# A change to a kernel

A Trainium2 kernel in raw Bass. Each change is traced through the code before it is run; then its result is given, and at the end why.

## The inputs

The reference program's inputs, by name, type and shape:

~~~text
x: float32 [2, 256, 128]
ctx_768: float32 [2, 512, 96]
L0_xattn_Wq: float32 [128, 1024]
L0_xattn_Wk: float32 [96, 1024]
L0_xattn_Wv: float32 [96, 1024]
L0_xattn_Wout: float32 [1024, 128]
L0_xattn_bout: float32 [128]
L0_ffn_Wg: float32 [128, 8]
L0_ffn_bg: float32 [8]
L0_ffn_We: float32 [8, 128, 128]
L0_ffn_be: float32 [8, 128]
L1_xattn_Wq: float32 [128, 128]
L1_xattn_bq: float32 [128]
L1_xattn_Wk: float32 [96, 128]
L1_xattn_bk: float32 [128]
L1_xattn_Wv: float32 [96, 128]
L1_xattn_bv: float32 [128]
L1_ffn_Wg: float32 [8, 128]
L1_ffn_W1: float32 [8, 512, 128]
L1_ffn_b1: float32 [8, 512]
L1_ffn_Wo: float32 [128, 256]
L1_ffn_bo: float32 [128]
L2_xattn_W_d2v: float32 [128, 96]
L2_xattn_b_d2v: float32 [128]
L2_xattn_W_img: float32 [128, 128]
L2_xattn_b_img: float32 [128]
L2_xattn_W_txt: float32 [128, 128]
L2_xattn_b_txt: float32 [128]
L2_xattn_W_att0: float32 [64, 128]
L2_xattn_b_att0: float32 [64]
L2_xattn_W_att1: float32 [64, 128]
L2_xattn_b_att1: float32 [64]
L2_xattn_W_f1: float32 [512, 256]
L2_xattn_b_f1: float32 [512]
L2_xattn_W_f2: float32 [128, 512]
L2_xattn_b_f2: float32 [128]
L2_ffn_sim_matrix: float32 [128, 16]
L2_ffn_gates: float32 [16]
L2_ffn_q_proj: float32 [16, 128, 128]
L2_ffn_k_proj: float32 [16, 128, 128]
L2_ffn_v_proj: float32 [16, 128, 128]
L2_ffn_o_proj: float32 [16, 128, 128]
L3_xattn_Wq: float32 [128, 128]
L3_xattn_bq: float32 [128]
L3_xattn_Wkv: float32 [256, 96]
L3_xattn_bkv: float32 [256]
L3_xattn_Wo: float32 [128, 128]
L3_xattn_bo: float32 [128]
L3_ffn_Wr: float32 [128, 8]
L3_ffn_W1: float32 [8, 128, 512]
L3_ffn_W3: float32 [8, 128, 512]
L3_ffn_W2: float32 [8, 512, 128]
~~~

## The kernel

This version passes the check below. Parts that the changes do not touch are left out, as marked.

~~~python
from contextlib import ExitStack
import concourse.bass as bass
from concourse import mybir
F32 = mybir.dt.float32
BF16 = mybir.dt.bfloat16
ALU = mybir.AluOpType
ACT = mybir.ActivationFunctionType
X = mybir.AxisListType.X
RMAX = bass.bass_isa.ReduceOp.max
P = 128
B = 2
D = 128
C = 96
N = 512
T = N // P
M = 1024
MT = M // P
KB = M // B
BIG = 3.0e38
ROUND = 12582912.0
class Chain:
    def __init__(self, engine, semaphore):
        self.engine, self.semaphore = engine, semaphore
# ... lines 24 to 39 left out
def build(nc, i, out):
    with ExitStack() as ctx:
        def sb(name, shape, dt=F32):
            return ctx.enter_context(nc.sbuf_tensor(name, shape, dt))
        def sem(name):
            return ctx.enter_context(nc.semaphore(name))
        PS = ctx.enter_context(nc.psum_tensor("PS", [P, 8, 512], F32))
        def bank(b):
            return PS[:, b, :]
# ... lines 49 to 53 left out
        ident = sb("ident", [P, P])
# ... lines 55 to 89 left out
        def const_pool(pool):
            nc.gpsimd.memset(ident[:], 0.0).then_inc(ident_done, 1)
# ... lines 92 to 96 left out
            nc.gpsimd.tensor_copy(identb[:], ident[:]).then_inc(ident_done, 1)
        LN_BANK = 7
        def ln_dve(dve, link, n):
# ... lines 100 to 111 left out
            for t in range(T):
                nc.vector.tensor_scalar(xn[:, t, cols], x[:, t, cols], moments[:, t, 0:1], rstd[:, t:t + 1],
                                        ALU.subtract, ALU.mult).then_inc(ln_rows, 1)
# ... lines 115 to 118 left out
        def warm_pe(b, count):
            for _ in range(count):
                nc.tensor.matmul(bank(b), identb[:], pick5[:, 0:4, :], start=True, stop=True)
# ... lines 122 to 151 left out
        row_sum = sb("row_sum", [P, T])
        row_inv = sb("row_inv", [P, T])
# ... lines 154 to 174 left out
        def fold_turn_pe(pe, w, rows, banks, heads=FOLD_HEADS):
            for half in range(2):
                for h in heads[half]:
                    q = h % 4
                    ins = nc.tensor.transpose(bank(banks[half])[:, q * P:q * P + rows], w[:, h * D:(h + 1) * D],
                                              ident[0:rows, 0:rows])
                ins.then_inc(fold_turned, 1)
        def fold_first_pe(pe):
            pe.wait_ge(ident_done, 3)
            pe.wait_ge(l0_first_loaded, 16 * 2)
            nc.tensor.transpose(bank(2)[:, 0:P], wq[:, 0:D], ident[:])
            nc.tensor.transpose(bank(2)[:, P:P + C], wk[:, 0:D], ident[0:C, 0:C]).then_inc(fold_turned, 1)
# ... lines 187 to 189 left out
            for half in range(2):
                for q in range(4):
                    ins = nc.tensor.transpose(bank(half)[0:C, q * P:(q + 1) * P], ctx_rows[:, 4 * half + q, :], ident[:])
# ... lines 193 to 252 left out
        def l0_turn_pe(pe, h, t):
            pe.wait_ge(l0_probs, T * h + (t + 1))
            for half, free in ((0, l0_free_a), (1, l0_free_b)):
                pe.wait_ge(free, T * h + (t + 1))
                for q in range(4):
                    k = 4 * half + q
                    ins = nc.tensor.transpose(bank(4 + half)[:, q * P:(q + 1) * P],
                                              probs[:, t % 2, k * P:(k + 1) * P], ident[:])
# ... lines 261 to 322 left out
        def l0_max_dve(dve, link, h, t):
# ... lines 324 to 326 left out
            nc.vector.tensor_scalar(neg_max[:, t:t + 1], row_max[:, t:t + 1], -S0, None, ALU.mult).then_inc(l0_negmax, 1)
# ... lines 328 to 330 left out
        def l0_head_dve(dve, link, h, last):
# ... lines 332 to 345 left out
            link(nc.vector.reciprocal(row_inv[:], row_sum[:]))
# ... lines 347 to 353 left out
            for t in range(T):
                ins = nc.vector.scalar_tensor_tensor(out=x[:, t, :], in0=quarters(6)[:, t, :], scalar=row_inv[:, t:t + 1],
                                                     in1=x[:, t, :], op0=ALU.mult, op1=ALU.add)
# ... lines 357 to 377 left out
        def l0_exp_act(act, h, t):
            act.wait_ge(l0_negmax, T * h + (t + 1))
            nc.scalar.activation(probs[:, t % 2, :].rearrange("p (b k) -> p b k", b=2), PS[:, 2 * (t % 2):2 * (t % 2) + 2, :],
                                 ACT.Exp, bias=neg_max[:, t:t + 1], scale=S0,
                                 accum_out=row_sum[:, t:t + 1]).then_inc(l0_probs, 1)
# ... lines 383 to 431 left out
        logits = sb("logits", [P, T, 16])
# ... lines 433 to 436 left out
        comb = sb("comb", [P, T, 16])
        total = sb("total", [P, T])
# ... lines 439 to 448 left out
        def top_dve(link, values, E):
            for t in range(T):
                ins = nc.vector.max(top8[:, t, :], values[:, t, 0:E])
            link(ins)
        def top2_dve(link, values, E):
            link(nc.vector.tensor_copy(top_keys[:, :, 0:2], top8[:, :, 0:2]))
            for t in range(T):
                ins = nc.vector.match_replace(left[:, t, 0:E], top_keys[:, t, :], values[:, t, 0:E], NO_KEY)
            link(ins)
        def shift_dve(link, values, E):
            nc.vector.tensor_tensor(shifted[:, :, 0:E], values[:, :, 0:E], top8[:, :, 0:1].broadcast_to([P, T, E]), ALU.subtract).then_inc(gate_shifted, 1)
# ... lines 460 to 462 left out
        def weights_dve(link, E, eps_of_all=0.0, eps=0.0, among=None):
            if among is None:
                link(nc.vector.scalar_tensor_tensor(out=comb[:, :, 0:E], in0=left[:, :, 0:E], scalar=NO_KEY, in1=gate[:, :, 0:E],
                                                    op0=ALU.is_equal, op1=ALU.mult))
            else:
                link(nc.vector.tensor_tensor(comb[:, :, 0:E], gate[:, :, 0:E], among[:, :, 0:E], ALU.mult))
            link(nc.vector.tensor_reduce(total[:], comb[:, :, 0:E], X, ALU.add))
            if eps_of_all:
                link(nc.vector.tensor_reduce(total2[:], gate[:, :, 0:E], X, ALU.add))
                link(nc.vector.scalar_tensor_tensor(out=total[:], in0=total2[:], scalar=eps_of_all, in1=total[:],
                                                    op0=ALU.mult, op1=ALU.add))
            if eps:
                link(nc.vector.tensor_scalar(total[:], total[:], eps, None, ALU.add))
            link(nc.vector.reciprocal(total[:], total[:]))
            link(nc.vector.tensor_tensor(comb[:, :, 0:E], comb[:, :, 0:E], wide(total[:], E), ALU.mult))
# ... lines 478 to 495 left out
        def l1_centre_pool(pool, link):
            pool.wait_ge(early_loaded, 16 * 16)
            nc.gpsimd.tensor_copy(we_first[:], we[:, :, 0])
            link(nc.gpsimd.tensor_tensor(wg1[:], wg1[:], wg1_row[:], ALU.subtract))
            nc.gpsimd.tensor_copy(wg1[0:1, :], bg1[0:1, :])
            link(nc.gpsimd.tensor_tensor(we[:], we[:], wide(we_first[:], D), ALU.subtract))
            nc.gpsimd.tensor_copy(we[:, :, 0], be1_cols[:]).then_inc(l1_centred, 1)
        def l1_prepare_pe(pe):
            pe.wait_ge(early_loaded, 16 * 16)
            pe.wait_ge(l1_centred, 1)
            for half in range(2):
                for q in range(4):
                    ins = nc.tensor.transpose(bank(half)[:, q * P:(q + 1) * P], we[:, 4 * half + q, :], ident[:])
# ... lines 509 to 525 left out
        def l1_dve(dve, link):
            dve.wait_ge(constants, 1)
            dve.wait_ge(router_logits, 1)
            scores = bank(6)[:, 0:T * E1].rearrange("p (t e) -> p t e", t=T)
            top_dve(link, scores, E1)
            shift_dve(link, scores, E1)
            top2_dve(link, scores, E1)
# ... lines 533 to 535 left out
            for pair in range(2):
                dve.wait_ge(l1_y, 4 * pair + 2)
                for e in range(4):
                    for t, half, b in L1_ORDER[4 * pair:4 * pair + 2]:
                        ins = nc.vector.scalar_tensor_tensor(out=x[:, t, :], in0=quarters(b)[:, e, :], scalar=comb[:, t, e:e + 1],
                                                             in1=x[:, t, :], op0=ALU.mult, op1=ALU.add)
# ... lines 542 to 546 left out
        def l1_act(act):
            act.wait_ge(l1_comb, 1)
            for pair in range(2):
                for t, half, b in L1_ORDER[4 * pair + 2:4 * pair + 4]:
                    act.wait_ge(l1_y, 4 * pair + 3 + t % 2)
                    for q in range(4):
                        ins = nc.scalar.activation(weighted1[:, t, q, :], quarters(b)[:, q, :], ACT.Copy,
                                                   scale=comb[:, t, 4 + q:5 + q])
# ... lines 555 to 573 left out
        att = place(0, [P, T, KB])
        attT = place(2048, [P, T, KB]).rearrange("p t (k q) -> p t k q", q=P)
# ... lines 576 to 582 left out
        att_exp = sem("att_exp")
        att_ready = sem("att_ready")
# ... lines 585 to 611 left out
        def att_scores_pe(pe, n, qT, kT, keys):
            for t in range(T):
                b = t // 2
                nc.tensor.matmul(bank(t)[:, 0:keys], qT[:, t * P:(t + 1) * P], kT[:, b * keys:(b + 1) * keys],
                                 start=True, stop=True).then_inc(att_scores, 1)
        def att_turn_pe(pe, n, t, keys, ready, count):
            pe.wait_ge(ready, count + t + 1)
            if T * n + t >= 2:
                pe.wait_ge(att_copied[t % 2], 2 * n + t // 2)
            for k in range(keys // P):
                ins = nc.tensor.transpose(bank(4 + t % 2)[:, k * P:(k + 1) * P], att[:, t, k * P:(k + 1) * P], ident[:])
            ins.then_inc(att_turned, 1)
        def att_out_pe(pe, n, t, keys, v):
            pe.wait_ge(att_copied[t % 2], 2 * n + t // 2 + 1)
            K = keys // P
            for k in range(K):
                ins = nc.tensor.matmul(bank(6)[:, t * P:(t + 1) * P], attT[:, t, k, :], v[:, K * (t // 2) + k, :],
                                       start=(k == 0), stop=(k == K - 1))
            ins.then_inc(att_out, 1)
        def att_max_dve(dve, link, n, t, keys, scale):
            dve.wait_ge(att_scores, T * n + t + 1)
            link(nc.vector.tensor_reduce(row_max[:, t:t + 1], bank(t)[:, 0:keys], X, ALU.max))
            nc.vector.tensor_scalar(neg_max[:, t:t + 1], row_max[:, t:t + 1], -scale, None, ALU.mult).then_inc(att_negmax, 1)
# ... lines 635 to 642 stand in the diff
        def l2_pe(pe):
            pe.wait_ge(ln_xT, 3)
            nc.tensor.matmul(bank(6), wq2[:], xT[:], start=True, stop=True).then_inc(l2_query_ps, 1)
            pe.wait_ge(l2_keyT, 2)
            pe.wait_ge(l2_value, 2)
            pe.wait_ge(l2_query, 1)
            att_scores_pe(pe, 0, queryT, keyT, KB)
            for t in range(T):
                att_turn_pe(pe, 0, t, KB, att_exp, 0)
                if t >= 1:
                    att_out_pe(pe, 0, t - 1, KB, value)
            att_out_pe(pe, 0, T - 1, KB, value)
        def l2_act(act):
            act.wait_ge(l2_query_ps, 1)
            nc.scalar.activation(queryT[:], bank(6), ACT.Identity, bias=bq2[:]).then_inc(l2_query, 1)
            att_exp_act(act, 0, KB, S2)
            for t in (0, 2):
                att_copy(act, act_copy, 0, t, KB)
        def l2_dve(dve, link):
            for t in range(T):
                att_max_dve(dve, link, 0, t, KB, S2)
            for t in (1, 3):
                att_copy(dve, nc.vector.tensor_copy, 0, t, KB)
            link(nc.vector.reciprocal(row_inv[:], row_sum[:]))
            dve.wait_ge(att_out, T)
            for t in range(T):
                nc.vector.scalar_tensor_tensor(out=x[:, t, :], in0=quarters(6)[:, t, :], scalar=row_inv[:, t:t + 1],
                                               in1=x[:, t, :], op0=ALU.mult, op1=ALU.add).then_inc(x_updated, 1)
        E3 = 8
        H3 = 256
        room2 = sb("room2", [P, 8192])
        w1 = room2[:, 0:4096].rearrange("p (e c d) -> p e c d", e=E3, c=4)
        w1T = room2[:, 4096:8192].rearrange("p (e h) -> p e h", e=E3)
        wg3 = sb("wg3", [E3, D])
        wg3T = sb("wg3T", [P, E3])
        wo3 = sb("wo3", [P, H3])
        wo3T = sb("wo3T", [P, 2, D])
        bo3 = sb("bo3", [P, D])
        b1_cols = sb("b1_cols", [P, E3, 4])
        w1_first = sb("w1_first", [P, E3, 4])
        wg3_first = sb("wg3_first", [E3, 1])
# ... lines 684 to 698 left out
        def l3_centre_pool(pool, link):
# ... lines 700 to 702 left out
            nc.gpsimd.tensor_scalar(wg3[:], wg3[:], wg3_first[:], None, ALU.subtract)
            for e in range(E3):
                ins = nc.gpsimd.tensor_tensor(w1[:, e, :, :], w1[:, e, :, :], wide(w1_first[:, e, :], D), ALU.subtract)
# ... lines 706 to 710 left out
        def l3_prepare_pe(pe):
            pe.wait_ge(early_loaded, 16 * 16)
            pe.wait_ge(l3_ones, 2)
            nc.tensor.transpose(bank(4)[:, 0:E3], wg3[:], ident[0:E3, 0:E3])
            for k in range(2):
                ins = nc.tensor.transpose(bank(4)[:, (k + 1) * P:(k + 2) * P], wo3[:, k * P:(k + 1) * P], ident[:])
            ins.then_inc(l3_w_turned, 1)
        def l3_w1_pe(pe, e, b):
            for c in range(4):
                ins = nc.tensor.transpose(bank(b)[:, c * P:(c + 1) * P], w1[:, e, c, :], ident[:])
# ... lines 721 to 727 left out
        def l3_last_w1_pe(pe):
            for e in range(4, E3):
                l3_w1_pe(pe, e, e % 4)
        def l3_prepare_act(act):
            act.wait_ge(l3_w_turned, 5)
            act_copy(wg3T[:], bank(4)[:, 0:E3]).then_inc(l3_w, 1)
# ... lines 734 to 738 left out
        def l3_pe(pe):
            pe.wait_ge(ln_xT, 4)
            pe.wait_ge(l3_w, 6)
            for t in range(T):
                ins = nc.tensor.matmul(bank(6)[:, t * E3:(t + 1) * E3], xT[:, t * P:(t + 1) * P], wg3T[:], start=True, stop=True)
            ins.then_inc(router_logits, 1)
            pe.wait_ge(l3_w, 2 + E3)
            for e in range(E3):
                for t in range(T):
# ... lines 748 to 758 stand in the diff
                    ins = nc.tensor.matmul(bank(6)[:, t * P:(t + 1) * P], mixedT[:, k, t * P:(t + 1) * P], wo3T[:, k, :],
                                           start=(k == 0), stop=(k == 1))
            ins.then_inc(l3_out, 1)
        def l3_act(act):
            for e in range(E3):
                for t in range(T):
                    act.wait_ge(l3_hidden, T * e + (t + 1))
                    nc.scalar.activation(sig[:, t, :], bank(t)[:, H3:2 * H3], ACT.Sigmoid).then_inc(l3_sig, 1)
            for k in range(2):
                act.wait_ge(l3_turned, k + 1)
                act_copy(mixedT[:, k, :], bank(4 + k)).then_inc(l3_mixedT, 1)
        def l3_dve(dve, link):
# ... lines 771 to 787 stand in the diff
                        dve.wait_ge(l3_sig, T * e + (t + 1))
                        nc.vector.tensor_tensor(gated[:, t, :], bank(t)[:, 0:H3], sig[:, t, :], ALU.mult).then_inc(l3_used, 1)
                    if t >= 1:
                        u = t - 1
                        dve.wait_ge(l3_used, T * e + (u + 1))
# ... lines 793 to 798 stand in the diff
                nc.vector.tensor_tensor(x[:, t, :], x[:, t, :], quarters(6)[:, t, :], ALU.add).then_inc(x_updated, 1)
        S4 = float(D) ** -0.5
        F4 = 512
        D2V, IMG, TXT, ATT0, ATT1, FF1, FF2 = range(7)
        wd4 = sb("wd4", [P, C])
        wi4 = sb("wi4", [P, D])
        wt4 = sb("wt4", [P, D])
# ... lines 806 to 813 left out
        bf14 = sb("bf14", [P, 4])
# ... lines 815 to 830 left out
        ones = sb("ones", [P, P])
# ... lines 832 to 834 left out
        part_max = sb("part_max", [P, 8])
        chunk_max = sb("chunk_max", [P, 4])
        whole_max = sb("whole_max", [P, 8])
        i_scale = sb("i_scale", [P, 8])
        i_inv = sb("i_inv", [P, 8])
        both = sb("both", [P, 8])
        rounded = place(4096, [P, 4 * N])
        ints = sb("ints", [P, 4 * N], BF16)
# ... lines 843 to 847 left out
        hid4 = place(6144, [P, 4, N])
# ... lines 849 to 855 left out
        l4_part_max = sem("l4_part_max")
        l4_whole_max = sem("l4_whole_max")
        l4_ints = sem("l4_ints")
        l4_both = sem("l4_both")
        l4_ps = sem("l4_ps")
        l4_feat = sem("l4_feat")
# ... lines 862 to 864 left out
        l4_ints_last = sem("l4_ints_last")
        def l4_const_pool():
# ... lines 867 to 869 left out
            nc.gpsimd.memset(part_max[:], 0.0)
            nc.gpsimd.memset(ones[:], 1.0).then_inc(constants, 1)
        def ternary(link, w, q, j, rows, size):
            link(nc.vector.tensor_scalar(below[0:rows, 0:size], w, w_below[0:rows, j:j + 1], None, ALU.is_lt))
            link(nc.vector.scalar_tensor_tensor(out=q, in0=w, scalar=w_above[0:rows, j:j + 1], in1=below[0:rows, 0:size],
                                                op0=ALU.is_gt, op1=ALU.subtract))
        def l4_sums_dve(weights):
            for w, j in weights:
                axis = mybir.AxisListType.XY if w is wf14 else X
                ins = nc.vector.tensor_reduce(abs_sum[:, j:j + 1], w[:], axis, ALU.add, apply_absolute_value=True)
            return ins
        def l4_early_dve(dve, link, h, window):
            step = (h, window) if isinstance(h, int) else None
            if step == (3, 1):
                dve.wait_ge(l4_loaded, 16 * 17)
                dve.wait_ge(constants, 2)
                abs_max_dve(0, ctxT[:], rows=C)
                l4_sums_dve(((wd4, D2V), (wi4, IMG), (wt4, TXT)))
            elif step == (3, 2):
                l4_sums_dve(((wf24, FF2), (wf14, FF1)))
                nc.vector.tensor_reduce(abs_sum[0:64, ATT0:ATT1 + 1], wa4[:], X, ALU.add, apply_absolute_value=True).then_inc(l4_sums, 1)
            elif step == (4, 0):
                dve.wait_ge(l4_sums_ps, 1)
                link(nc.vector.tensor_tensor(w_scale[:], bank(7)[:, 0:7], one_over[:], ALU.mult))
                dve.sem_inc(l4_ternary, 1)
                link(nc.vector.tensor_scalar(w_scale[:], w_scale[:], 1e-5, None, ALU.max))
                link(nc.vector.tensor_scalar(w_above[:], w_scale[:], 0.5, None, ALU.mult))
                link(nc.vector.tensor_scalar(w_below[:], w_scale[:], -0.5, None, ALU.mult))
# ... lines 898 to 912 left out
            elif step == (6, 1):
                dve.wait_ge(l4_feat, 2)
                abs_max_dve(1, ctx_feat[:])
# ... lines 916 to 918 left out
            elif step == (7, 1):
                dve.wait_ge(l4_feat, 4)
                abs_max_dve(2, ctx_feat[:])
                link(nc.vector.tensor_reduce(cat[:, N:N + B], ctx_feat[:].rearrange("p (b k) -> p b k", b=B), X, ALU.add))
                link(nc.vector.tensor_scalar(cat[:, N:N + B], cat[:, N:N + B], 1.0 / KB, None, ALU.mult))
            elif step == (7, 2):
                scale_dve(dve, link, 2, ATT0)
                nc.vector.tensor_tensor(both[:, 6:7], i_scale[:, 2:3], w_scale[:, ATT1:ATT1 + 1], ALU.mult).then_inc(l4_both, 1)
                ints_dve(link, 2, ctx_feat[:], M, work=rounded_ctx)
        def l4_early_pe(pe, h, point):
            step = (h, point) if isinstance(h, int) else None
            if step == (4, 0):
                pe.wait_ge(l4_sums, 1)
                nc.tensor.matmul(bank(7)[:, 0:7], ones[:], abs_sum[:], start=True, stop=True).then_inc(l4_sums_ps, 1)
# ... lines 933 to 947 left out
            elif step == (6, 2):
                pe.wait_ge(l4_feat, 2)
            elif step in ((6, 0), (6, 1), (7, 0), (7, 1)):
                n = 2 * (h - 6) + point
                w, rows = ((tdT, C), (tiT, P))[n // 2]
                pe.wait_ge(l4_ints, n // 2 + 1)
                if n > 0:
                    pe.wait_ge(l4_feat, n)
                half = n % 2
                nc.tensor.matmul(bank(7), w[:], ints[0:rows, half * 512:(half + 1) * 512], start=True, stop=True).then_inc(l4_ps, 1)
        def l4_early_act(act, h, point):
# ... lines 959 to 968 left out
            elif step in ((6, 0), (6, 1), (7, 0), (7, 1)):
                n = 2 * (h - 6) + point
                act.wait_ge(l4_ps, n + 1)
                act.wait_ge(l4_both, n // 2 + 1)
                half = n % 2
                nc.scalar.activation(ctx_feat[:, half * 512:(half + 1) * 512], bank(7), ACT.Identity,
                                     bias=(bd4, bi4)[n // 2][:], scale=both[:, n // 2:n // 2 + 1]).then_inc(l4_feat, 1)
        def scale_dve(dve, link, n, weight, both_now=True):
            dve.wait_ge(l4_whole_max, n + 1 if n < 3 else 2 * n - 1)
            whole = whole_max[:, n:n + 1] if n < 3 else bank(1)[:, 0:1]
            link(nc.vector.tensor_scalar(i_scale[:, n:n + 1], whole, 1e-8, 1.0 / 127.0, ALU.max, ALU.mult))
            link(nc.vector.reciprocal(i_inv[:, n:n + 1], i_scale[:, n:n + 1]))
            if both_now:
                both_dve(n, weight)
        def both_dve(n, weight):
            nc.vector.tensor_tensor(both[:, n:n + 1], i_scale[:, n:n + 1], w_scale[:, weight:weight + 1], ALU.mult).then_inc(l4_both, 1)
        def ints_dve(link, n, src, size, rows=P, work=None, at_word=0):
# ... lines 986 to 1000 stand in the diff
        def whole_max_pe(pe, n):
            pe.wait_ge(l4_part_max, 2 * n - 2)
            nc.tensor.transpose(bank(0)[0:1, 0:P], part_max[:, n:n + 1], ident[:]).then_inc(l4_whole_max, 1)
            pe.wait_ge(l4_part_max, 2 * n - 1)
            nc.tensor.matmul(bank(1)[:, 0:1], ones[0:1, :], most4[0:1, n:n + 1], start=True, stop=True).then_inc(l4_whole_max, 1)
        def whole_max_dve(dve, n):
            dve.wait_ge(l4_whole_max, 2 * n - 2)
            nc.vector.tensor_reduce(most4[0:1, n:n + 1], bank(0)[0:1, 0:P], X, ALU.max).then_inc(l4_part_max, 1)
        def whole_max_pool(pool, n):
            pool.wait_ge(l4_part_max, n + 1)
            nc.gpsimd.partition_all_reduce(whole_max[:, n:n + 1], part_max[:, n:n + 1], P, RMAX).then_inc(l4_whole_max, 1)
        def l4_ctx_dve(dve):
            for l in range(2):
                dve.wait_ge(l4_ps, 7 + l)
                for copy in range(2):
                    nc.vector.scalar_tensor_tensor(
                        out=value4[:, l, :, 64 * copy:64 * (copy + 1)], in0=bank(4 + l).rearrange("p (k o) -> p k o", k=MT),
                        scalar=both[:, (2, 6)[l]:(2, 6)[l] + 1],
                        in1=ba4_rows[:, l, :].unsqueeze(1).broadcast_to([P, MT, 64]), op0=ALU.mult, op1=ALU.add).then_inc(l4_value, 1)
        def l4_ctx_pe(pe):
            pe.wait_ge(x_updated, 4 * T)
            pe.wait_ge(l4_ints, 3)
            for l in range(2):
                for half in range(2):
                    ins = nc.tensor.matmul(bank(2 * l + half), taT[:, l, :, :], ints[:, half * 512:(half + 1) * 512], start=True, stop=True)
                ins.then_inc(l4_ps, 1)
            for l in range(2):
                for k in range(MT):
                    ins = nc.tensor.matmul(bank(4 + l)[:, k * 64:(k + 1) * 64], ints[:, k * P:(k + 1) * P], taT[:, l, 0, :], start=True, stop=True)
                ins.then_inc(l4_ps, 1)
# ... lines 1031 to 1034 left out
            ins.then_inc(l4_w_turned, 1)
        def l4_ctx_act(act):
            act.wait_ge(l4_both, 4)
            act.wait_ge(l4_ba, 16 * 4)
            for l in range(2):
                act.wait_ge(l4_ps, 5 + l)
                nc.scalar.activation(key4[:, l, :].rearrange("p (b k) -> p b k", b=2), PS[:, 2 * l:2 * l + 2, :], ACT.Identity,
# ... lines 1042 to 1047 stand in the diff
            whole_max_dve(dve, 3)
            dve.wait_ge(ln_xT, 5)
            scale_dve(dve, link, 3, TXT, both_now=False)
            dve.wait_ge(l4_ps, 8)
            ints_dve(link, 3, xT[:], N)
            both_dve(3, TXT)
            l4_ctx_dve(dve)
# ... lines 1055 to 1068 stand in the diff
            abs_max_dve(4, cat[:])
            whole_max_dve(dve, 4)
            l5_sim_dve(dve, link)
            scale_dve(dve, link, 4, FF1, both_now=False)
# ... lines 1073 to 1086 stand in the diff
            dve.wait_ge(l4_both, 7)
            dve.wait_ge(l4_ps, 14)
            for t in range(T):
                nc.vector.scalar_tensor_tensor(out=x[:, t, :], in0=bank(t)[:, 0:P], scalar=both[:, 5:6], in1=x[:, t, :],
                                               op0=ALU.mult, op1=ALU.add).then_inc(x_updated, 1)
        def l4_pe(pe):
            pe.wait_ge(l4_wT, 2)
            whole_max_pe(pe, 3)
            l5_norm_pe(pe)
            warm_pe(3, 6)
            pe.wait_ge(l4_ints, 4)
            nc.tensor.matmul(bank(7), ttT[:], ints[:, 0:N], start=True, stop=True).then_inc(l4_ps, 1)
            for l in range(2):
                n = l + 1
                if l == 0:
                    pe.wait_ge(l4_feat, 7)
                else:
                    pe.wait_ge(l4_fused, 1)
# ... lines 1105 to 1115 stand in the diff
            pe.wait_ge(l4_ints, 5)
            for c in range(4):
                nc.tensor.matmul(bank(c), tf1T[:, 0, c * P:(c + 1) * P], ints[:, 0:N], start=True, stop=False)
                nc.tensor.matmul(bank(c), tf1T[:, 1, c * P:(c + 1) * P], wide(ints[:, N:N + B], N // B),
                                 start=False, stop=True).then_inc(l4_ps, 1)
            warm_pe(5, 6)
            whole_max_pe(pe, 5)
            warm_pe(5, 10)
            for c in range(4):
                if c == 1:
                    warm_pe(5, 4)
                if c < 3:
                    pe.wait_ge(l4_ints, 6 + c)
                else:
                    pe.wait_ge(l4_ints_last, 1)
                for t in range(T):
                    ins = nc.tensor.matmul(bank(t)[:, 0:P], ints[:, c * N + t * P:c * N + (t + 1) * P], tf2T[:, c, :],
                                           start=(c == 0), stop=(c == 3))
            ins.then_inc(l4_ps, 1)
        def l4_attended_pe(pe, n, l, t):
            pe.wait_ge(att_copied[t % 2], 2 * n + t // 2 + 1)
            K = KB // P
            for k in range(K):
                ins = nc.tensor.matmul(bank(6)[:, t * P:(t + 1) * P], value4[:, l, K * (t // 2) + k, :], attT[:, t, k, :],
                                       start=(k == 0), stop=(k == K - 1))
            ins.then_inc(att_out, 1)
        def l4_act(act):
            act.wait_ge(l4_ps, 9)
            act.wait_ge(l4_both, 5)
# ... lines 1145 to 1152 stand in the diff
                act.wait_ge(l4_ps, 10 + c)
                nc.scalar.activation(hid4[:, c, :], bank(c), ACT.Relu, bias=bf14[:, c:c + 1], scale=both[:, 4:5]).then_inc(l4_feat, 1)
        E5 = 16
        K5 = N // B
        S5 = float(D) ** -0.5
        proj5 = place_weights(0, [P, E5, 3 * D])
        oproj5 = place_weights(6144, [P, E5, D])
        sim5 = sb("sim5", [P, E5])
        squares5 = sb("squares5", [P, E5])
        norm5 = sb("norm5", [P, E5])
# ... lines 1163 to 1197 left out
        def l5_squares_dve(dve):
            dve.wait_ge(late_loaded, 16 * 15)
            nc.vector.tensor_tensor(squares5[:], sim5[:], sim5[:], ALU.mult).then_inc(l5_squares, 1)
        def l5_norm_pe(pe):
            pe.wait_ge(l5_squares, 1)
            nc.tensor.matmul(bank(6)[:, 0:E5], ones[:], squares5[:], start=True, stop=True).then_inc(l5_norm_ps, 1)
# ... lines 1204 to 1206 left out
        def l5_sim_dve(dve, link):
            dve.wait_ge(l5_gate, 1)
            link(nc.vector.tensor_scalar(gates5[:], gates5[:], 1.0, None, ALU.add))
            link(nc.vector.reciprocal(gates5[:], gates5[:]))
            dve.wait_ge(l5_norm, 1)
            nc.vector.tensor_tensor(sim5[:], sim5[:], norm5[:], ALU.mult).then_inc(l5_sim, 1)
        def l5_sim_act(act):
            act.wait_ge(late_loaded, 16 * 15)
            nc.scalar.activation(gates5[:], gates5[:], ACT.Exp, scale=-1.0).then_inc(l5_gate, 1)
# ... lines 1216 to 1221 left out
        def l5_router_dve(dve, link):
            dve.wait_ge(ln_rows, 6 * T)
            link(nc.vector.scalar_tensor_tensor(out=xnorm5[:], in0=moments[:, :, 1], scalar=float(D), in1=rstd[:],
                                                op0=ALU.mult, op1=ALU.mult))
            link(nc.vector.tensor_tensor(xnorm5[:], xnorm5[:], rstd[:], ALU.mult))
# ... lines 1227 to 1229 left out
            link(nc.vector.tensor_tensor(logits[:], bank(6)[:, 0:T * E5].rearrange("p (t e) -> p t e", t=T), wide(xnorm5[:], E5), ALU.mult))
            link(nc.vector.tensor_tensor(logits[:], logits[:], gates5[:].unsqueeze(1).broadcast_to([P, T, E5]), ALU.subtract))
            top_dve(link, logits, E5)
            link(nc.vector.tensor_scalar(peak5[:], top8[:, :, 0], 0.0, None, ALU.max))
            nc.vector.scalar_tensor_tensor(out=shifted[:], in0=logits[:], scalar=0.0, in1=wide(peak5[:], E5),
                                           op0=ALU.max, op1=ALU.subtract).then_inc(gate_shifted, 1)
            nc.vector.tensor_scalar(idle5[:], top8[:, :, 0], 0.0, None, ALU.is_le)
            top2_dve(link, logits, E5)
            link(nc.vector.scalar_tensor_tensor(out=chosen[:], in0=left[:], scalar=NO_KEY, in1=wide(idle5[:], E5),
                                                op0=ALU.is_equal, op1=ALU.mult))
            link(nc.vector.scalar_tensor_tensor(out=chosen[:], in0=logits[:], scalar=0.0, in1=chosen[:],
# ... lines 1241 to 1243 left out
            for k in range(3):
                part = parts5[:, :, k * E5:(k + 1) * E5]
                link(nc.vector.tensor_copy(part, comb[:]))
                if k < 2:
                    link(nc.vector.tensor_tensor(comb[:], comb[:], part, ALU.subtract))
# ... lines 1249 to 1252 left out
        def l5_router_pe(pe):
# ... lines 1254 to 1260 left out
            warm_pe(3, 8)
# ... lines 1262 to 1289 left out
        def l5_sum_dve(dve, phase, source):
            dve.sem_inc(l5_scaled[phase], 2)
            with dve.Fori(0, E5 // 2) as pair:
                for k in range(2):
                    dve.wait_ge(l5_weight[phase], 2 * pair + (k + 1))
                    dve.wait_ge(l5_used[phase], 2 * pair + (k + 1))
                    nc.vector.tensor_tensor(scaled[:, k, :], source[:], bank(4 + k), ALU.mult).then_inc(l5_scaled[phase], 1)
        def l5_pe(pe):
# ... lines 1298 to 1302 left out
            for k in range(2):
                for t in range(T):
                    ins = nc.tensor.transpose(bank(4 + k)[:, t * P:(t + 1) * P], qkv5[:, t, k * D:(k + 1) * D], ident[:])
# ... lines 1306 to 1309 left out
            for t in range(T):
                att_turn_pe(pe, 3, t, K5, att_exp, 3 * T)
# ... lines 1312 to 1315 left out
            for t in range(T):
                ins = nc.tensor.transpose(bank(7)[:, t * P:(t + 1) * P], o5[:, t, :], ident[:])
# ... lines 1318 to 1321 left out
        def l5_act(act):
# ... lines 1323 to 1327 left out
            att_exp_act(act, 3, K5, S5)
            for t in (0, 2):
                att_copy(act, act_copy, 3, t, K5)
            act.wait_ge(l5_o_turned, 1)
            act_copy(o5T[:], bank(7)).then_inc(l5_oT, 1)
        def l5_dve(dve, link):
# ... lines 1334 to 1339 left out
            for t in range(T):
                att_max_dve(dve, link, 3, t, K5, S5)
            for t in (1, 3):
                att_copy(dve, nc.vector.tensor_copy, 3, t, K5)
            dve.wait_ge(att_exp, 4 * T)
            link(nc.vector.reciprocal(row_inv[:], row_sum[:]))
            for t in range(T):
                dve.wait_ge(att_out, 4 * T)
                nc.vector.tensor_scalar(o5[:, t, :], quarters(6)[:, t, :], row_inv[:, t:t + 1], None, ALU.mult).then_inc(l5_o, 1)
# ... lines 1349 to 1419 left out
        def l6_prepare_pe(pe):
            pe.wait_ge(late_loaded, 16 * 15)
            nc.tensor.transpose(bank(0)[:, 0:P], wq6[:], ident[:])
            nc.tensor.transpose(bank(0)[:, P:2 * P], wo6[:], ident[:])
            for k in range(2):
                ins = nc.tensor.transpose(bank(0)[0:C, (2 + k) * P:(3 + k) * P], wkv6[:, k, :], ident[:])
# ... lines 1426 to 1453 left out
        def split_parts(engine_inc, engine, link, parts, whole, done):
            for a in range(3):
                ins = engine.tensor_copy(parts[:, a, :], whole)
                if a < 2:
                    link(ins)
                    engine_inc.sem_inc(done, 1)
                    link(engine.tensor_tensor(whole, whole, parts[:, a, :], ALU.subtract))
# ... lines 1461 to 1510 left out
        def l6_row_scores_pe(pe, h, t, free=True):
# ... lines 1512 to 1514 left out
            nc.tensor.matmul(bank(t % 2), query6_stack[0:R6, at(h), t * P:(t + 1) * P], key6_stack[0:R6, at(h), b * KB:(b + 1) * KB],
# ... lines 1516 to 1521 left out
        def l6_st_pe(pe, h, b, first=False):
# ... lines 1523 to 1526 left out
            for k in range(4):
                ins = nc.tensor.matmul(bank(3 + 2 * b + k // 2)[:, (k % 2) * K5:(k % 2 + 1) * K5],
                                       key6_stack[:, at(h), b * KB + k * P:b * KB + (k + 1) * P],
# ... lines 1530 to 1539 left out
        def l6_o_turn_pe(pe, q):
            pe.wait_ge(l6_o_pair, q + 1)
            for u in range(2):
                ins = nc.tensor.transpose(bank(2)[:, 256 + u * P:256 + (u + 1) * P], o6_pair[:, u * P:(u + 1) * P], ident[:])
# ... lines 1544 to 1579 left out
        def l6_pe(pe):
# ... lines 1581 to 1587 left out
            warm_pe(5, 2)
            l6_row_scores_pe(pe, 0, 2)
            warm_pe(5, 2)
            l6_row_scores_pe(pe, 0, 3)
            pe.wait_ge(l6_copied[1], 1)
            for t in range(T):
                warm_pe(5, 2)
# ... lines 1595 to 1622 left out
            for t in range(T):
                nc.tensor.transpose(bank(S6_BANK[t])[:, 0:P], o6_norm[:, t, :], ident[:]).then_inc(l6_o_turned, 1)
# ... lines 1625 to 1628 left out
        def l6_max_dve(dve, h, side, first=False, tiles=range(T)):
            if not first and 0 in tiles:
                dve.wait_ge(l6_max_parts, h - 1)
            for t in tiles:
                dve.wait_ge(l6_row_scores, T * h + (t + 1))
                nc.vector.tensor_reduce(max6[:, side, t:t + 1], bank(t % 2), X, ALU.max).then_inc(l6_max, 1)
# ... lines 1635 to 1648 left out
        def l6_head_dve(dve, link, h, q, side, turn=True, rows=True):
# ... lines 1650 to 1657 left out
        def l6_dve(dve, link):
# ... lines 1659 to 1666 left out
            nc.vector.tensor_tensor(q6_parts[:, 2, :], query6, q6_parts[:, 1, :], ALU.subtract).then_inc(l6_q_parts, 1)
# ... lines 1668 to 1674 left out
            for h in (1, 2):
                l6_max_dve(dve, h + 2, h % 2, tiles=(0, 1))
                l6_rows_dve(dve, h + 1)
                l6_max_dve(dve, h + 2, h % 2, tiles=(2, 3))
# ... lines 1679 to 1700 left out
        def l6_head_act(act, h, q, side, probs_free=True, copy=True, turned=True):
            for b in range(B):
# ... lines 1703 to 1705 left out
                nc.scalar.activation(probs6[:, side, b, :].rearrange("p (c n) -> p c n", c=2), PS[:, 3 + 2 * b:5 + 2 * b, :], ACT.Exp,
                                     scale=S6).then_inc(l6_probs, 1)
# ... lines 1708 to 1727 left out
        def l6_parts_pool(pool, link, h, side, turned=True):
# ... lines 1729 to 1732 left out
            link(nc.gpsimd.tensor_tensor(rest6[:], max6[:, side, :], max_parts[:, :, TOP6], ALU.subtract))
            link(nc.gpsimd.tensor_tensor(max_parts[:, :, TOP6 + 1], rest6[:], zero6[:], ALU.add))
            nc.gpsimd.tensor_tensor(max_parts[:, :, TOP6 + 2], rest6[:], max_parts[:, :, TOP6 + 1], ALU.subtract).then_inc(l6_max_parts, 1)
# ... lines 1736 to 1839 left out
        def l7_router_pe(pe):
# ... lines 1841 to 1845 left out
            warm_pe(3, 13)
# ... lines 1847 to 1860 left out
        def l7_router_dve(dve, link):
            dve.wait_ge(router_logits, 4)
            link(nc.vector.tensor_scalar(logits[:, :, 0:E7], bank(6)[:, 0:T * E7].rearrange("p (t e) -> p t e", t=T),
                                         1e4, -1e4, ALU.min, ALU.max))
            top_dve(link, logits, E7)
            shift_dve(link, logits, E7)
            top2_dve(link, logits, E7)
# ... lines 1868 to 1871 left out
            link(nc.vector.scalar_tensor_tensor(out=place7[:], in0=before, scalar=1.0, in1=chosen7[:],
                                                op0=ALU.add, op1=ALU.mult))
# ... lines 1874 to 1876 left out
            for k in range(3):
                part = parts5[:, :, k * E5:k * E5 + E7]
                link(nc.vector.tensor_copy(part, comb[:, :, 0:E7]))
                if k < 2:
                    link(nc.vector.tensor_tensor(comb[:, :, 0:E7], comb[:, :, 0:E7], part, ALU.subtract))
# ... lines 1882 to 1995 left out
        def l7_spread_dve(dve, e, slot, pair):
            dve.wait_ge(l7_token_place, e + 1)
            rows = slice(2 * slot * NS7, 2 * (slot + 1) * NS7)
            for out, part, c in ((spread7[:, slot, :], slice(0, P), 0), (rest7[rows, at(pair), :].rearrange("p a n -> p (a n)"), rows, 1)):
                ins = nc.vector.scalar_tensor_tensor(out=out, in0=token_place7[part, :], scalar=slot7[part, c:c + 1],
                                                     in1=bank(6)[part, :], op0=ALU.is_equal, op1=ALU.mult)
            ins.then_inc(l7_spread, 1)
        def l7_hidden_dve(dve, e):
            for p in range(2):
                dve.wait_ge(l7_silu, 2 * e + (p + 1))
                nc.vector.tensor_tensor(hidden7T[:, 2 * p:2 * p + 2, :], silu7[:, p, :].rearrange("p (c n) -> p c n", c=2),
                                        bank(2 * p + 1)[:, 0:2 * CAP7].rearrange("p (c n) -> p c n", c=2), ALU.mult).then_inc(l7_hidden, 1)
# ... lines 2008 to 2032 left out
        def _(sp):
# ... lines 2034 to 2058 left out
            sp.dma_start(bo3[:], row(i["L1_ffn_bo"], P)).then_inc(early_loaded, 16)
# ... lines 2060 to 2074 left out
            for c in range(4):
                sp.dma_start(bf14[:, c:c + 1], i["L2_xattn_b_f1"][c * P:(c + 1) * P].unsqueeze(1)).then_inc(l4_loaded, 16)
# ... lines 2077 to 2129 left out
        def _(pe):
# ... lines 2131 to 2136 left out
            warm_pe(5, 6)
# ... lines 2138 to 2141 left out
            l3_first_w1_pe(pe)
            pe.wait_ge(l3_w, 1)
            warm_pe(0, 6)
            ln_pe(pe, 2, 0)
            l2_pe(pe)
            l3_prepare_pe(pe)
            l3_last_w1_pe(pe)
# ... lines 2149 to 2154 stand in the diff
            l4_pe(pe)
            warm_pe(7, 16)
            ln_pe(pe, 5, 3)
            l5_router_pe(pe)
            l5_pe(pe)
            warm_pe(7, 17)
            ln_pe(pe, 6, 3)
            l6_pe(pe)
            l7_numbers_pe(pe)
            warm_pe(7, 16)
# ... lines 2165 to 2168 left out
        def _(act):
# ... lines 2170 to 2182 left out
            l3_w1_act(act, range(4, E3))
            ln_act(act, 3)
            gate_act(act, 2, E3)
# ... lines 2186 to 2235 left out
~~~

## The check

Each version is built for the chip and then run in the instruction-level simulator with its race detector on. The run must end, and the outputs must be finite and agree with the reference within bounds. A version can fail by a data race, a semaphore race, a deadlock, NaN or inf, wrong values, a read of memory that it has not written, or a refusal by the build. The simulator fills memory that was never written with NaN and refuses most reads of bytes that still belong to an earlier tile. The race detector takes semaphore waits and drains, with what follows from them, as order. Queue order serves between TensorE's matmuls and transposes, except in the row-tile case below; on another engine it does not order a compute instruction's write after an earlier compute instruction's read, whatever the distance. It also counts as data races, when nothing orders them, two engines on one PSUM bank and 32-partition quadrant, reads included; two matmuls from different row tiles of one tiling mode into one bank and quadrant; and two Pool instructions in which different Q7 cores both read or both write the same 16 partitions, the cores being counted from each operand's start partition. A wait on an engine's compute instruction covers its earlier compute instructions. Most reads of SBUF or PSUM bytes last written under another tensor's name are refused, padding included.

## Change 1, to the kernel above

~~~diff
--- before.py
+++ after.py
@@ -635,8 +635,8 @@
         def att_copy(eng, copy, n, t, keys):
             eng.wait_ge(att_turned, T * n + t + 1)
             copy(attT[:, t, 0:keys // P, :], bank(4 + t % 2)[:, 0:keys].rearrange("p (k q) -> p k q", q=P)).then_inc(att_copied[t % 2], 1)
-        def att_exp_act(act, n, keys, scale):
-            for t in range(T):
+        def att_exp_act(act, n, keys, scale, tiles=range(T)):
+            for t in tiles:
                 act.wait_ge(att_negmax, T * n + t + 1)
                 nc.scalar.activation(att[:, t, 0:keys], bank(t)[:, 0:keys], ACT.Exp, bias=neg_max[:, t:t + 1], scale=scale,
                                      accum_out=row_sum[:, t:t + 1]).then_inc(att_exp, 1)
@@ -748,11 +748,15 @@
                     if e > 0:
                         pe.wait_ge(l3_used, T * (e - 1) + (t + 1))
                     nc.tensor.matmul(bank(t), xT[:, t * P:(t + 1) * P], w1T[:, e, :], start=True, stop=True).then_inc(l3_hidden, 1)
+            warm_pe(7, 2)
             for k in range(2):
                 for t in range(T):
+                    if k == 0 and t > 0:
+                        warm_pe(7, 2)
                     pe.wait_ge(l3_mixed, T * E3 + t + 1)
                     ins = nc.tensor.transpose(bank(4 + k)[:, t * P:(t + 1) * P], mixed[:, t, k * P:(k + 1) * P], ident[:])
                 ins.then_inc(l3_turned, 1)
+            warm_pe(7, 3)
             pe.wait_ge(l3_mixedT, 2)
             for t in range(T):
                 for k in range(2):
@@ -771,17 +775,12 @@
             for t in range(T):
                 nc.vector.memset(mixed[:, t, :], 0.0).then_inc(l3_mixed, 1)
             dve.wait_ge(router_logits, 2)
-            link(nc.vector.tensor_copy(logits[:, :, 0:E3], bank(6)[:, 0:T * E3].rearrange("p (t e) -> p t e", t=T)))
-            top_dve(link, logits, E3)
-            shift_dve(link, logits, E3)
-            top2_dve(link, logits, E3)
+            scores = bank(6)[:, 0:T * E3].rearrange("p (t e) -> p t e", t=T)
+            top_dve(link, scores, E3)
+            shift_dve(link, scores, E3)
+            top2_dve(link, scores, E3)
             dve.wait_ge(gate_exp, 2)
             weights_dve(link, E3, eps_of_all=1e-9)
-            link(nc.vector.tensor_reduce(total[:], comb[:, :, 0:E3], X, ALU.add))
-            for t in range(T):
-                ins = nc.vector.scalar_tensor_tensor(out=x[:, t, :], in0=bo3[:], scalar=total[:, t:t + 1], in1=x[:, t, :],
-                                                     op0=ALU.mult, op1=ALU.add)
-            link(ins)
             for e in range(E3):
                 for t in range(T + 1):
                     if t < T:
@@ -793,6 +792,11 @@
                         dve.wait_ge(l3_mixed, T * e + (u + 1))
                         nc.vector.scalar_tensor_tensor(out=mixed[:, u, :], in0=gated[:, u, :], scalar=comb[:, u, e:e + 1],
                                                        in1=mixed[:, u, :], op0=ALU.mult, op1=ALU.add).then_inc(l3_mixed, 1)
+            link(nc.vector.tensor_reduce(total[:], comb[:, :, 0:E3], X, ALU.add))
+            for t in range(T):
+                ins = nc.vector.scalar_tensor_tensor(out=x[:, t, :], in0=bo3[:], scalar=total[:, t:t + 1], in1=x[:, t, :],
+                                                     op0=ALU.mult, op1=ALU.add)
+            link(ins)
             l5_squares_dve(dve)
             dve.wait_ge(l3_out, 1)
             for t in range(T):
@@ -986,15 +990,13 @@
             work = rounded if work is None else work
             w, q = work[0:rows, at_word:at_word + size], ints[0:rows, at_word:at_word + size]
             link(nc.vector.tensor_scalar(w, src, i_inv[0:rows, n:n + 1], ROUND, ALU.mult, ALU.add))
-            link(nc.vector.tensor_scalar(w, w, ROUND + 127.0, ROUND - 128.0, ALU.min, ALU.max))
-            nc.vector.tensor_scalar(q, w, ROUND, None, ALU.subtract).then_inc(l4_ints, 1)
+            nc.vector.tensor_scalar(q, w, ROUND, 127.0, ALU.subtract, ALU.min).then_inc(l4_ints, 1)
         def l4_ints_pool(pool, link):
             pool.wait_ge(l4_inv, 1)
             pool.wait_ge(l4_feat, 11)
             w = rounded[:, 3 * N:4 * N]
             link(nc.gpsimd.tensor_scalar(w, hid4[:, 3, :], i_inv[:, 5:6], ROUND, ALU.mult, ALU.add))
-            link(nc.gpsimd.tensor_scalar(w, w, ROUND + 127.0, ROUND - 128.0, ALU.min, ALU.max))
-            nc.gpsimd.tensor_scalar(ints[:, 3 * N:4 * N], w, ROUND, None, ALU.subtract).then_inc(l4_ints_last, 1)
+            nc.gpsimd.tensor_scalar(ints[:, 3 * N:4 * N], w, ROUND, 127.0, ALU.subtract, ALU.min).then_inc(l4_ints_last, 1)
         def abs_max_dve(n, src, rows=P, axis=X):
             nc.vector.tensor_reduce(part_max[0:rows, n:n + 1], src, axis, ALU.max, apply_absolute_value=True).then_inc(l4_part_max, 1)
         most4 = sb("most4", [1, 8])
@@ -1042,6 +1044,10 @@
                                      bias=ba4[:, l:l + 1], scale=both[:, (2, 6)[l]:(2, 6)[l] + 1]).then_inc(l4_feat, 1)
             act.wait_ge(l4_w_turned, 2)
             act_copy(tf1T[:], bank(6).bitcast(BF16).rearrange("p (h f) -> p h f", h=2)).then_inc(l4_wT, 1)
+        def l4_shares_dve(dve, link, n, t):
+            dve.wait_ge(att_exp, T * n + t + 1)
+            link(nc.vector.reciprocal(row_inv[:, t:t + 1], row_sum[:, t:t + 1]))
+            nc.vector.tensor_scalar(att[:, t, :], att[:, t, :], row_inv[:, t:t + 1], 0.1, ALU.mult, ALU.mult).then_inc(att_ready, 1)
         def l4_dve(dve, link):
             dve.wait_ge(ln_rows, 5 * T)
             abs_max_dve(3, xn[:], axis=mybir.AxisListType.XY)
@@ -1055,14 +1061,14 @@
             l5_norm_dve(dve)
             for l in range(2):
                 n = l + 1
-                for t in range(T):
+                for t in (0, 1):
                     att_max_dve(dve, link, n, t, KB, S4)
-                for t in range(T):
-                    dve.wait_ge(att_exp, T * n + t + 1)
-                    link(nc.vector.reciprocal(row_inv[:, t:t + 1], row_sum[:, t:t + 1]))
-                    nc.vector.tensor_scalar(att[:, t, :], att[:, t, :], row_inv[:, t:t + 1], 0.1, ALU.mult, ALU.mult).then_inc(att_ready, 1)
-                for t in (1, 3):
-                    att_copy(dve, nc.vector.tensor_copy, n, t, KB)
+                l4_shares_dve(dve, link, n, 0)
+                for t in (2, 3):
+                    att_max_dve(dve, link, n, t, KB, S4)
+                for t in (1, 2, 3):
+                    l4_shares_dve(dve, link, n, t)
+                att_copy(dve, nc.vector.tensor_copy, n, 3, KB)
                 dve.wait_ge(att_out, T * (n + 1))
                 nc.vector.tensor_tensor(cat[:, 0:N], cat[:, 0:N], bank(6), ALU.add).then_inc(l4_fused, 1)
             dve.wait_ge(l4_fused, 2)
@@ -1073,14 +1079,18 @@
             ints_dve(link, 4, cat[:], N + B)
             both_dve(4, FF1)
             for c in range(4):
-                dve.wait_ge(l4_feat, 8 + c)
-                ins = nc.vector.tensor_reduce(chunk_max[:, c:c + 1], hid4[:, c, :], X, ALU.max, apply_absolute_value=True)
+                dve.wait_ge(l4_ps, 10 + c)
+                ins = nc.vector.tensor_reduce(chunk_max[:, c:c + 1], bank(c), X, ALU.max)
             link(ins)
-            abs_max_dve(5, chunk_max[:])
+            dve.wait_ge(l4_both, 6)
+            link(nc.vector.scalar_tensor_tensor(out=chunk_max[:], in0=chunk_max[:], scalar=both[:, 4:5], in1=bf14[:],
+                                                op0=ALU.mult, op1=ALU.add))
+            nc.vector.tensor_reduce(part_max[:, 5:6], chunk_max[:], X, ALU.max).then_inc(l4_part_max, 1)
             whole_max_dve(dve, 5)
             scale_dve(dve, link, 5, FF2, both_now=False)
             dve.sem_inc(l4_inv, 1)
             for c in range(3):
+                dve.wait_ge(l4_feat, 8 + c)
                 ints_dve(link, 5, hid4[:, c, :], N, at_word=c * N)
             both_dve(5, FF2)
             link(nc.vector.tensor_tensor(x[:], x[:], bf24[:].unsqueeze(1).broadcast_to([P, T, D]), ALU.add))
@@ -1105,11 +1115,14 @@
                 att_scores_pe(pe, n, cat, key4[:, l, :], KB)
                 if l == 0:
                     pe.wait_ge(l4_value, 4)
-                for t in range(T):
-                    att_turn_pe(pe, n, t, KB, att_ready, T * l)
-                    if t >= 1:
-                        l4_attended_pe(pe, n, l, t - 1)
-                l4_attended_pe(pe, n, l, T - 1)
+                att_turn_pe(pe, n, 0, KB, att_ready, T * l)
+                l4_attended_pe(pe, n, l, 0)
+                att_turn_pe(pe, n, 1, KB, att_ready, T * l)
+                att_turn_pe(pe, n, 2, KB, att_ready, T * l)
+                l4_attended_pe(pe, n, l, 1)
+                att_turn_pe(pe, n, 3, KB, att_ready, T * l)
+                for t in (2, 3):
+                    l4_attended_pe(pe, n, l, t)
             warm_pe(3, 5)
             whole_max_pe(pe, 4)
             warm_pe(3, 8)
@@ -1145,8 +1158,10 @@
             nc.scalar.activation(cat[:, 0:N], bank(7), ACT.Identity, bias=bt4[:], scale=both[:, 3:4]).then_inc(l4_feat, 1)
             l5_sim_act(act)
             for l in range(2):
-                att_exp_act(act, l + 1, KB, S4)
-                for t in (0, 2):
+                att_exp_act(act, l + 1, KB, S4, (0, 1))
+                att_copy(act, act_copy, l + 1, 0, KB)
+                att_exp_act(act, l + 1, KB, S4, (2, 3))
+                for t in (1, 2):
                     att_copy(act, act_copy, l + 1, t, KB)
             act.wait_ge(l4_both, 6)
             for c in range(4):
@@ -2149,6 +2164,7 @@
             warm_pe(5, 2)
             ln_pe(pe, 3, 5)
             l3_pe(pe)
+            warm_pe(7, 5)
             l4_ctx_pe(pe)
             warm_pe(7, 4)
             ln_pe(pe, 4)
~~~

### Trace

1. Hunks in order.
 - `att_exp_act` gains `tiles`.
 - `l3_pe` gains `warm_pe(7, ...)` on bank 7.
 - `l3_dve` reads `scores` in bank 6 instead of copying to `logits`. The `total`/`bo3`/`x` block moves after the expert loop.
 - `ints_dve` and `l4_ints_pool` go from three instructions to two, without the lower clamp.
 - New `l4_shares_dve` touches `row_inv`, `att` and `att_ready`.
 - `l4_dve` attention is reordered, and the copy of tile 1 moves to ACT.
 - The FF maximum now reads `bank(c)` after `l4_ps` instead of `hid4` after `l4_feat`. It is combined with `both` and `bf14`, and waits on `l4_feat` move to the `ints_dve` loop.
 - `l4_pe` turns and attended matmuls are reordered.
 - `l4_act` exps and copies are reordered.
 - `warm_pe(7, 5)` is added before `l4_ctx_pe`.

2. `tiles=range(T)` leaves the l2 and l5 callers unchanged. With (0, 1) and (2, 3), ACT waits `att_negmax` at Tn+1, Tn+2, then Tn+3, Tn+4, and DVE produces the maxima in that order.

3. Could a warm matmul strike bank 7 while another engine reads it? `l3_pe` begins with `pe.wait_ge(ln_xT, 4)`, the fourth normalised copy, and the printed L3 work uses banks 0 to 6. The warm matmuls stand before, between or after the transposes into banks 4 and 5, with no open accumulation group in bank 7. `identb` and `pick5` are already operands of earlier warm calls. The body of `ln_pe` is left out, so nothing more is claimed about it.

4. `scores` in bank 6: `max`, `tensor_tensor` and `match_replace` each take one PSUM tensor input, the other being SBUF (`top8`, `top_keys`). E3 = 8 values suit the top eight. The next PE write to bank 6 is the `wo3T` matmul, behind `pe.wait_ge(l3_mixedT, 2)`. That needs `l3_mixed` at T*E3+t+1, from DVE instructions after the linked `match_replace`. L5 writes all of `logits` before reading it, so the missing copy starves no printed reader.

5. Moved `x` update: `comb` is only read in the expert loop, and `total` was last read by the linked multiply in `weights_dve`. The new reduce is linked, the four updates end in `link(ins)`, and the later add to `x` waits `l3_out`. `bo3` is read later than before, after `router_logits` 2, which PE signals after `early_loaded` 256.

6. Rounding: src is at most 127 scales in magnitude because `i_scale` is the maximum over 127, so rounding gives at least -127. For n = 5 the input is a Relu output. Dropping the lower clamp changes nothing. The first instruction stores fp32 `w` and is linked, and the second subtracts ROUND, takes min 127 and writes an exact bf16 integer. The Pool form has both operands in SBUF.

7. Does the new attention order block itself? For n = 1:
 - PE scores tiles 0 to 3, giving `att_scores` 8.
 - DVE takes max 0 and 1; ACT runs exp 0 and 1; DVE shares 0 gives `att_ready` 1; PE turns 0 (`att_turned` 5).
 - ACT copies 0 (`att_copied[0]` 3) and PE attends 0.
 - DVE takes max 2 and 3 and shares 1, 2, 3. PE turns 1 (`att_copied[1]` is already 2) and turns 2 (`att_copied[0]` ≥ 3).
 - ACT exps 2 and 3 then copies 1, making `att_copied[1]` 3. PE attends 1 and turns 3.
 - DVE copies 3, making 4, and PE attends 2 and 3.
 There is no cycle.

8. Can ACT and DVE increments of `att_copied[1]` be mistaken for each other? DVE's copy 3 waits `att_turned` 4n+4, set by turn 3, which waited `att_copied[1]` ≥ 2n+1, ACT's increment. The two are ordered, so every wait has one possible meaning. Turn 2 rewrites bank 4 only after copy 0, and turn 3 rewrites bank 5 only after copy 1. For n = 2, `l4_fused` 1 lies before the scores, so `att`, `row_inv` and `neg_max` of the previous pass are finished with.

9. FF maximum. PE increments `l4_ps` to 10+c after bank c. DVE now does
 `dve.wait_ge(l4_ps, 10 + c)` and `nc.vector.tensor_reduce(chunk_max[:, c:c + 1], bank(c), X, ALU.max)`.
 ACT does `act.wait_ge(l4_ps, 10 + c)` and `nc.scalar.activation(hid4[:, c, :], bank(c), ACT.Relu, ...)`.
 What orders these two reads? For c = 0, both are released by `l4_ps` 10. ACT additionally waits `l4_both` 6, from `both_dve(4, FF1)`, which precedes the DVE reduce in DVE's queue. That orders ACT after `both_dve`, not after the reduce. DVE's `l4_feat` wait now comes only after all four reduces. For c = 3 the picture is the same with `l4_ps` 13. No semaphore passes between the reduce and the Relu on bank c in either direction. The Trainium skill's PSUM page says two engines in one bank and quadrant collide even when both only read, and the check counts that as a data race. All 128 partitions of all four banks are involved, so the suspicion becomes a finding.

10. Who guards the overwrite of these banks afterwards? PE's second FF stage, at c = 0, waits `l4_ints` 6 and then writes `bank(t)[:, 0:P]` for t = 0..3. `l4_ints` 6 comes from `ints_dve` after `dve.wait_ge(l4_feat, 8)`, which is only ACT's Relu of bank 0. The former code waited `l4_feat` 11 before the maximum, and hence before `l4_inv` and all ints. Now banks 1, 2 and 3 may be written while ACT still owes or performs its Relu reads of them. The DVE reads are closed by `link(ins)`. This is a second unordered pair, a write against a read.

11. Values of the new maximum: `both[:, 4:5]` is positive, so max(scale*x)+bias is the scaled maximum plus bias. A negative overall maximum is caught by the 1e-8 floor in `scale_dve`. `dve.wait_ge(l4_both, 6)` orders the scalar read, and `chunk_max` is linked before the in-place step and again before `part_max`. `bf14` is SBUF and has the shape [P, 4]. Numerically the step holds, and the counts (`l4_both` 3, 4, 5, 6, 7; `l4_feat` 7 before the hidden chunks) agree.

12. Weighing: attention, rounding and L3 changes close. The bank c read by ACT and DVE with no order between them is met first and exists on every schedule as an unordered pair; the overwrite of banks 1 to 3 follows. Nothing found stops the run earlier or spoils the build. The forecast is a PSUM bank race reported between the DVE `tensor_reduce` and the ACT Relu in the FF stage of L4.

Verdict before the run: it fails with a data race (chance of passing: 3 in 100).

### Result

The version failed with a data race.

~~~text
PsumBankConflict: PSUM bank conflict (core 0): Activation READ(PS) and the earlier DVE READ(PS) both use PSUM bank 0, partitions 0-31, and nothing orders them: the earlier instruction is DVE instruction #452 and engine Activation is only synchronized with DVE instructions through #451.
Prior Instruction I-4542 : DVE TensorReduce wait:S[l4_ps]>=10 out=[dt.float32@chunk_max_set:[[4, 128], [1, 1]]] in=[dt.float32@PS_set:[[4096, 128], [1, 512]]] op=AluOpType.max axis=AxisListType.X 
Current Instruction I-3457 : ACT Activation wait:S[l4_ps]>=10 out=[dt.float32@room_set+6144:[[12288, 128], [1, 512]]] in=[dt.float32@PS_set:[[4096, 128], [1, 512]], dt.float32@bf14_set:[[4, 128], [1, 1]], dt.float32@both_set+4:[[8, 128], [1, 1]], 0] func=ActivationFunctionType.Relu  update:S[l4_feat]++1
~~~

## Trying a fix

Step 9 found this fault: DVE #452, I-4542, is the bank 0 reduce; `both_dve(4, FF1)` precedes it, so Activation I-3457 is ordered only through #451. Step 10's overwrite also needs a guard, as does `whole_max_pe(pe, 5)`, which writes banks 0 and 1 without awaiting their Relus.

~~~diff
--- before.py
+++ after.py
@@ -1078,9 +1078,9 @@
             scale_dve(dve, link, 4, FF1, both_now=False)
             ints_dve(link, 4, cat[:], N + B)
-            both_dve(4, FF1)
             for c in range(4):
                 dve.wait_ge(l4_ps, 10 + c)
                 ins = nc.vector.tensor_reduce(chunk_max[:, c:c + 1], bank(c), X, ALU.max)
             link(ins)
+            both_dve(4, FF1)
             dve.wait_ge(l4_both, 6)
             link(nc.vector.scalar_tensor_tensor(out=chunk_max[:], in0=chunk_max[:], scalar=both[:, 4:5], in1=bf14[:],
@@ -1133,6 +1133,8 @@
                                  start=False, stop=True).then_inc(l4_ps, 1)
             warm_pe(5, 6)
+            pe.wait_ge(l4_feat, 9)
             whole_max_pe(pe, 5)
             warm_pe(5, 10)
+            pe.wait_ge(l4_feat, 11)
             for c in range(4):
                 if c == 1:
~~~

`l4_both` 6 now follows all four reduces, so every Relu does too. `l4_feat` 9 closes the Relus of banks 0 and 1 before the whole-maximum writes, and 11 closes all four before the second stage. No count changes. The Relus need only first-stage matmuls and `l4_both` 6, so no wait cycle appears. The maximum still comes from PSUM. What remains is a later fault that the stop hid, in left-out lines or values. Chance of passing: 88 in 100.

The patched version passed the check.

The pass confirms the new place of `both_dve(4, FF1)` in the simulator; the patched version was not run on a chip. Real order cures the fault, but more than needed: the Relu of bank 0 now waits for all four reduces, where one count per reduce would let it start after the first. The whole-maximum writes to banks 0 and 1 now wait for the Relus of both banks; that order is needed, except that the write to bank 0 also waits for the Relu of bank 1. No run tested the `l4_feat` 9 wait alone.

## Why change 1 failed

The deciding rule is in the Trainium skill's PSUM page, and the check applies it: two engines on one bank and quadrant conflict, reads included. Formerly DVE waited for `l4_feat` 8 + c and read `hid4` in SBUF, so ACT alone read the bank at that point, and the same wait covered PE's later writes.

A chip can be harmed: that page gives `PSUM_COLLISION` and wrong data for overlapping ScalarE and VectorE reads, and nothing here held the two reads of a bank apart.

The trace in hindsight. The forecast was right, and step 9 decided it. Steps 10 and 12 are incomplete: they follow only the second FF stage and miss `whole_max_pe(pe, 5)`. Released by `l4_part_max` 8 and 9, it wrote `bank(0)[0:1, 0:P]` and `bank(1)[:, 0:1]` with no wait on ACT's Relu, so bank 0 was exposed too. The patched version guards these writes with `l4_feat` 9 and those of the second stage with `l4_feat` 11; neither overwrite was reported by a run. Step 3 left the body of `ln_pe` open. The patched version's pass supports, in the simulator, the closures for attention order, rounding and L3, which it keeps.

To carry over. When a reduction is moved from an SBUF copy to the PSUM bank behind it, look for order between its read and any other engine's read of that bank in the same 32-partition quadrants, and recheck every later PE write to those banks that the removed wait used to cover.
